# A change to a kernel

A Trainium2 kernel in raw Bass. Each change is traced through the code before it is run; then its result is given, and at the end why.

## The inputs

The reference program's inputs, by name, type and shape:

~~~text
L0_attn_a_x: float32 [8, 512, 128]
L0_attn_a_Wq: float32 [128, 128]
L0_attn_a_Wk: float32 [128, 128]
L0_attn_a_Wv: float32 [128, 128]
L0_attn_a_Wo: float32 [128, 128]
L0_attn_b_W_attn: float32 [384, 128]
L0_attn_b_W_out: float32 [128, 128]
L0_ffn_Ws: float32 [128, 8]
L0_ffn_bs: float32 [8]
L0_ffn_Wg: float32 [8, 128, 344]
L0_ffn_Wu: float32 [8, 128, 344]
L0_ffn_Wd: float32 [8, 344, 128]
L1_attn_a_Wk: float32 [128, 1024]
L1_attn_a_Wv: float32 [128, 1024]
L1_attn_a_Wq: float32 [128, 1024]
L1_attn_a_Wbeta: float32 [128, 16]
L1_attn_a_Wout: float32 [1024, 128]
L1_attn_b_Wq: float32 [128, 128]
L1_attn_b_Wk: float32 [128, 128]
L1_attn_b_Wv: float32 [128, 128]
L1_attn_b_Wp: float32 [128, 128]
L1_attn_b_bp: float32 [128]
L1_attn_b_rel_embed: float32 [256, 128]
L1_ffn_gate_w: float32 [8, 128]
L1_ffn_down_w: float32 [8, 64, 128]
L1_ffn_down_b: float32 [8, 64]
L1_ffn_up_w: float32 [8, 128, 64]
L1_ffn_up_b: float32 [8, 128]
~~~

## The kernel

This version passes the check below. Parts that the changes do not touch are left out, as marked.

~~~python
from contextlib import ExitStack
import concourse.bass as bass
from concourse import mybir
F32 = mybir.dt.float32
BF16 = mybir.dt.bfloat16
ACT = mybir.ActivationFunctionType
ALU = mybir.AluOpType
AX = mybir.AxisListType
P = 128
T = 512
NT = T // P
H = 16
HD = P // H
DM = 64
NC2 = H * DM // P
E = 8
EPS = 1e-5
MASKED = -1e30
Q_PART = [0, 1, 2, 0, 1, 0]
K_PART = [0, 0, 0, 1, 1, 2]
SLOTS = len(Q_PART)
KROWS = SLOTS * HD
G4 = 4
NG = H // G4
BLOCKS = [(0, 0), (0, 1), (0, 2), (0, 3), (1, 1), (1, 2), (1, 3), (3, 3), (2, 2), (2, 3)]
SLOT = {b: n for n, b in enumerate(BLOCKS)}
COLS = len(BLOCKS) * P
JOBS = [[0], [1, 3], [2]]
JOB_AT = [0, 512, 1024]
JOB_N = [512, 512, 256]
LAYERS = ["attn_a", "moe_1", "attn_b", "moe_2", "lin_attn", "adapter_1", "rel_attn", "adapter_2"]
def build(nc, a_x, a_wq, a_wk, a_wv, a_wo, b_wattn, b_wout, m_ws, m_bs, m_wg, m_wu, m_wd,
          l_wk, l_wv, l_wq, l_wbeta, l_wout, r_wq, r_wk, r_wv, r_wp, r_bp, r_rel,
          d_gate, d_dw, d_db, d_uw, d_ub, out):
    B = a_x.shape[0]
    F = m_wg.shape[2]
    FT = [(j * P, min(P, F - j * P)) for j in range((F + P - 1) // P)]
    NF = len(FT)
    BN = d_dw.shape[1]
    KD = E * BN // P
    assert (a_x.shape[1], a_x.shape[2]) == (T, P) and r_rel.shape[0] == 2 * P and 2 * BN == P
    with ExitStack() as ctx:
        def sb(name, shape, dt=F32):
            return ctx.enter_context(nc.sbuf_tensor(name, shape, dt))
        def sem(name):
            return ctx.enter_context(nc.semaphore(name))
        ident = sb("ident", [P, P])
        identb = sb("identb", [P, P], BF16)
        mask_qk = sb("mask_qk", [P, P], BF16)
        mask_kq = sb("mask_kq", [P, P], BF16)
        keep_ge = sb("keep_ge", [P, P])
        ones = sb("ones", [P, P])
        half = sb("half", [P, 1])
        spread_q = sb("spread_q", [P, 3, H // 2, 2, 8, HD], BF16)
        spread_k = sb("spread_k", [P, 3, H // 2, 2, 8, HD], BF16)
# ... lines 56 to 58 left out
        before = sb("before", [P, E, E])
# ... lines 60 to 69 left out
        wd = sb("wd", [P, E, NF, P])
        wk_l = sb("wk_l", [P, H * DM])
        wv_l = sb("wv_l", [P, H * DM])
        wq_l = sb("wq_l", [P, H * DM])
        wbeta = sb("wbeta", [P, H])
        wout_l = sb("wout_l", [P, NC2, P])
        gateT = sb("gateT", [P, E])
        downT = sb("downT", [P, KD, P])
# ... lines 78 to 85 left out
        xn = sb("xn", [P, NT, P])
        xnT = sb("xnT", [P, T])
        values = sb("values", [P, NT, H, HD + 1])
        neg_maxT = sb("neg_maxT", [P, 2, T], BF16)
        WORK = 29800
# ... lines 91 to 105 left out
        NSTAGE = 3 + 1 + 4 + 2 + KD + KD
# ... lines 107 to 120 left out
        IC = 16
# ... lines 122 to 140 left out
        tot, at = part(at, [NT])
        l_qT, at = part(0, [NC2, T])
        l_kT, at = part(at, [NC2, T])
        l_k, at = part(at, [NT, H * DM])
        l_v, at = part(at, [NT, H * DM])
        l_vk, at = part(at, [NT, H * DM])
        l_sq, at = part(at, [2, T])
        l_sqk, at = part(at, [2, 512])
        l_wt, at = part(at, [2, 2, NT, P])
        l_st, at = part(at, [2, NT - 1, P])
        l_tmp, at = part(at, [2, NT, P])
        l_beta, at = part(at, [NT, H])
        l_ssum, at = part(at, [2, NT, H])
        l_rec, at = part(at, [2, NT, H])
        l_inv, at = part(at, [2, NT, H])
# ... lines 156 to 170 left out
        psum = ctx.enter_context(nc.psum_tensor("banks", [P, 8, 512], F32))
        def bank(n):
            return psum[:, n, :]
# ... lines 174 to 245 left out
        l_pq = sem("lin_qk_products")
        l_pn = sem("lin_kv_products")
        l_qk = sem("lin_qk_columns")
        l_kv = sem("lin_kv_rows")
        l_sqr = sem("lin_squares")
        l_ss = sem("lin_square_sums")
        l_sqks = sem("lin_key_squares")
        l_ssk = sem("lin_key_square_sums")
        l_ssc = sem("lin_square_sums_copied")
        l_norm = sem("lin_norms")
# ... lines 256 to 285 left out
        CONSTS = 6 + 2 * SLOTS + 3 + 4
        ROW_JOBS = [(3, 2, 0), (2, 3, 0), (0, 3, 3 * P), (1, 4, 0)]
# ... lines 288 to 305 left out
        lin_loads = [
            (wk_l[:, :], l_wk), (wv_l[:, :], l_wv), (wq_l[:, :], l_wq), (wbeta[:, :], l_wbeta),
            (wout_l[:, :, :], l_wout.rearrange("(c p) d -> p c d", p=P)),
        ]
# ... lines 310 to 320 left out
            def turn(b, last):
                if not last:
                    sp.wait_ge(x_done, 2)
                    sp.dma_start(x_next[:, :, :], x_rows[b + 1]).then_inc(x_in, 16)
                sp.wait_ge(x_done, 16)
                sp.dma_start(out_rows[b], x[:, :, :]).then_inc(x_out, 16)
                sp.wait_ge(ended, 4)
                sp.sem_clear(turn_sems)
                sp.nop().then_inc(started, 1)
                sp.wait_ge(x_out, 16 * b + 16)
                if not last:
                    sp.nop().then_inc(x_free, 1)
            with sp.Fori(0, B - 1) as b:
                turn(b, False)
            turn(B - 1, True)
        def pool_norm(eng, n):
            for t in range(NT):
                eng.wait_ge(normed, 12 * n + (5, 8, 11, 12)[t])
                eng.tensor_tensor(rstd[:, t:t + 1], rstd[:, t:t + 1], half[:, 0:1],
                                  ALU.pow).then_inc(rstd_ok, 1)
        def mask_q(eng, c, n):
            src = q_parts[:, n, 0:T].rearrange("p (t i) -> p i t", t=NT)[:, IC * c:IC * c + IC, :]
            return eng.tensor_tensor(q_masked[c % 2][:, n, :, :].rearrange("p i (t h) -> p i t h", t=NT),
                                     src.unsqueeze(3).to_broadcast([P, IC, NT, H]),
                                     head_of[:, :].unsqueeze(1).unsqueeze(1).to_broadcast([P, IC, NT, H]),
                                     ALU.mult)
        def pool_rel(eng):
            def mask(c):
                if c % 2 == 0:
                    return
                if c == 1:
                    eng.wait_ge(r_shift, 1)
                    eng.wait_ge(a_lo, 6)
                else:
                    eng.wait_ge(r_rel_ok, 2 * (IC // 8) * (c - 1))
                mask_q(eng, c, 1).then_inc(r_qmp, 1)
            mask(1)
            for c in range(P // IC):
                if c + 2 < P // IC:
                    mask(c + 2)
                eng.wait_ge(r_even, IC // 8 * (c + 1))
                for b in (0, 4, 7, 8):
                    v = sc[:, :, b, IC * c:IC * c + IC]
                    eng.affine_select(out=v, in_=v, compare_op=ALU.is_gt, fill=0.0, base=IC * c,
                                      pattern=[[0, H], [1, IC]],
                                      channel_multiplier=-1).then_inc(r_diag, 1)
        def pool_lin(eng):
            eng.wait_ge(xnT_ok, 5)
            eng.memset(l_st[:, :, :, :], 0.0).then_inc(l_zero, 1)
            for i in range(NC2):
                t, c = i // 2, i % 2
                eng.wait_ge(l_kv, i + 1)
                if i >= 2:
                    eng.wait_ge(l_ssk, i - 1)
                k = l_k[:, t, 512 * c:512 * c + 512]
                eng.tensor_tensor(l_sqk[:, i % 2, :], k, k, ALU.mult).then_inc(l_sqks, 1)
            eng.wait_ge(l_bok, 1)
            for c in range(NC2 + 2):
                if c < NC2:
                    eng.wait_ge(l_vks, c + 1)
                    v = l_v[:, :, P * c:P * c + P].rearrange("p t (r d) -> p t r d", r=2)
                    eng.tensor_tensor(v, v, l_beta[:, :, 2 * c:2 * c + 2].unsqueeze(3)
                                      .to_broadcast([P, NT, 2, DM]), ALU.mult).then_inc(l_bv, 1)
                if c >= 2:
                    eng.wait_ge(l_ts, c - 1)
                    eng.wait_ge(l_bv, c - 1)
                    v = l_v[:, :, P * (c - 2):P * (c - 1)]
                    eng.tensor_tensor(v, v, l_tmp[:, c % 2, :, :], ALU.add).then_inc(l_os, 1)
        @block.gpsimd
        def _(eng):
            zeros = [ident, identb, mask_qk, mask_kq, spread_q, spread_k, pick_max, neg_maxT]
            for z in zeros:
                eng.memset(z[...], 0.0).then_inc(zeroed, 1)
            for o in (keep_ge, head_of, pair_of, before, ones):
                eng.memset(o[...], 1.0).then_inc(zeroed, 1)
            eng.memset(half[:, :], -0.5).then_inc(zeroed, 1)
            eng.memset(values[:, :, :, HD:HD + 1], 1.0).then_inc(zeroed, 1)
            eng.wait_ge(zeroed, len(zeros) + 7)
            for m in (ident, identb):
                eng.affine_select(out=m[:, :], in_=m[:, :], compare_op=ALU.not_equal, fill=1.0, base=0,
                                  pattern=[[-1, P]], channel_multiplier=1).then_inc(const, 1)
            eng.affine_select(out=mask_qk[:, :], in_=mask_qk[:, :], compare_op=ALU.is_ge, fill=MASKED, base=0,
                              pattern=[[-1, P]], channel_multiplier=1).then_inc(const, 1)
            eng.affine_select(out=mask_kq[:, :], in_=mask_kq[:, :], compare_op=ALU.is_ge, fill=MASKED, base=0,
                              pattern=[[1, P]], channel_multiplier=-1).then_inc(const, 1)
            eng.affine_select(out=keep_ge[:, :], in_=keep_ge[:, :], compare_op=ALU.is_ge, fill=0.0, base=0,
                              pattern=[[-1, P]], channel_multiplier=1).then_inc(const, 1)
            eng.affine_select(out=before[:, :, :], in_=before[:, :, :], compare_op=ALU.is_gt, fill=0.0, base=0,
                              pattern=[[1, E], [-1, E]], channel_multiplier=0).then_inc(const, 1)
            n_const = 6
            for spread, of_slot in ((spread_q, Q_PART), (spread_k, K_PART)):
                for slot, x_part in enumerate(of_slot):
                    v = spread[:, x_part, :, :, slot, :]
                    eng.affine_select(out=v, in_=v, compare_op=ALU.not_equal, fill=1.0, base=0,
                                      pattern=[[-16, H // 2], [-8, 2], [-1, HD]],
                                      channel_multiplier=1).then_inc(const, 1)
                    n_const += 1
            for p3 in range(3):
                eng.wait_ge(const, n_const)
                eng.affine_select(out=pick_max[:, :, :], in_=pick_max[:, :, :], compare_op=ALU.not_equal,
                                  fill=1.0, base=-G4 * p3, pattern=[[-1, G4], [0, P]],
                                  channel_multiplier=1).then_inc(const, 1)
                n_const += 1
            for tab, n, width in ((head_of, H, HD), (pair_of, 2, DM)):
                eng.affine_select(out=tab[:, :], in_=tab[:, :], compare_op=ALU.is_ge, fill=0.0, base=0,
                                  pattern=[[-width, n]], channel_multiplier=1).then_inc(const, 1)
# ... lines 427 to 445 left out
        def spread_job(w, at):
            return 4 * (at // 2) + 2 * w + at % 2
        def wait_stacked(eng, n, w, at):
            if w == 0:
                eng.wait_ge(a_qst, H // 2 * n + at + 1)
            elif at < 2:
                eng.wait_ge(a_kst, 2 * n + at + 1)
            else:
                eng.wait_ge(a_ksa, (H // 2 - 2) * n + at - 1)
        def spread_bank(n, i):
            return (4 if n == 2 else 3) + i % 4
        def act_norm(eng, n):
            half_T = T // 2
            for i in range(2):
                eng.wait_ge(xn_T, 2 * n + i + 1)
                cols = slice(half_T * i, half_T * i + half_T)
                m = eng.activation(xnT[:, cols], bank(6 + i)[:, cols], ACT.Copy)
            m.then_inc(xnT_ok, 1)
        def act_parts(eng, n, scale):
            eng.wait_ge(a_proj, 3 * n + 1)
            eng.activation(qk_part(0, 0), bank(0), ACT.Copy, scale=scale).then_inc(a_hi, 1)
            eng.wait_ge(a_proj, 3 * n + 2)
            eng.activation(qk_part(1, 0), bank(1), ACT.Copy).then_inc(a_hi, 1)
            for w in range(2):
                eng.wait_ge(a_res, 2 * n + w + 1)
                eng.activation(qk_part(w, 1), res[:, w, :], ACT.Copy).then_inc(a_mid, 1)
        def act_stack(eng, n, w, at):
            i = spread_job(w, at)
            eng.wait_ge(a_spread, H * n + i + 1)
            eng.activation((q_st, k_st)[w][:, at, :], bank(spread_bank(n, i)),
                           ACT.Copy).then_inc((a_qst, a_ksa)[w], 1)
        def group_columns(eng, n, G, bk):
            eng.wait_ge(a_pv, H * n + G4 * (G + 1))
            if G >= 1:
                eng.wait_ge(a_rows, NG * n + G)
            eng.activation(xnT[:, :], bank(bk), ACT.Copy).then_inc(a_cols, 1)
        def act_attn(eng, n, scale):
            act_parts(eng, n, scale)
# ... lines 484 to 489 left out
            def max_rows(G):
                eng.wait_ge(a_maxT, NG * n + G + 1)
                if G >= 2:
                    eng.wait_ge(a_s2, 3 * (H * n + G4 * (G - 1)))
                eng.activation(neg_maxT[0:3 * G4, G % 2, :], bank(6 + G % 2)[0:3 * G4, 0:T // 2].bitcast(BF16),
                               ACT.Copy).then_inc(a_mrow, 1)
# ... lines 496 to 508 left out
            eng.wait_ge(a_oT, n + 1)
            eng.activation(xnT[:, :], bank(0), ACT.Copy).then_inc(a_oTs, 1)
        def act_moe(eng, n):
            eng.wait_ge(m_lgd, n + 1)
            eng.activation(ex[:, :, :], lgd[:, :, :], ACT.Exp).then_inc(m_ex, 1)
            for i in range(E * NF):
                w = FT[i % NF][1]
                eng.wait_ge(m_g, E * NF * n + i + 1)
                if i >= 2:
                    eng.wait_ge(m_h, E * NF * n + i - 1)
                eng.activation(silu[0:w, i % 2, :], bank(i % 2)[0:w, :], ACT.Silu).then_inc(m_silu, 1)
        def act_lin(eng):
            eng.wait_ge(l_bz, 1)
            eng.activation(l_beta[:, :, :], bank(6)[:, 0:NT * H].rearrange("p (t h) -> p t h", t=NT),
                           ACT.Exp, scale=-1.0).then_inc(l_be, 1)
            for i in range(2 * NC2):
                dst = (l_qT, l_kT)[i % 2][:, i // 2, :]
                eng.wait_ge(l_pq, i + 1)
                eng.activation(dst, bank(i % 2), ACT.Copy).then_inc(l_qk, 1)
                if i % 2 == 0:
                    eng.wait_ge(l_qk, i + 1)
                    if i >= 4:
                        eng.wait_ge(l_ss, i // 2 - 1)
                    eng.activation(l_sq[:, i // 2 % 2, :], dst, ACT.Square).then_inc(l_sqr, 1)
            eng.wait_ge(l_ssc, 1)
            eng.activation(l_inv[:, :, :, :], l_ssum[:, :, :, :], ACT.Sqrt).then_inc(l_norm, 1)
            def columns(c):
                eng.wait_ge(l_oT, c + 1)
                eng.activation(l_kT[:, c, :], bank(6 + c % 2), ACT.Copy).then_inc(l_oTs, 1)
            for c in range(NC2):
                eng.wait_ge(l_stp, c + 1)
                if c >= 2:
# ... lines 541 to 543 left out
                for r in range(2):
                    own = slice(DM * r, DM * r + DM)
                    i = eng.activation(l_st[own, c % 2, :, own],
                                       bank(2 + c % 2)[own, 0:(NT - 1) * P].rearrange("p (u d) -> p u d", d=P)[:, :, own],
                                       ACT.Copy)
                i.then_inc(l_sts, 1)
                if c >= 2:
                    columns(c - 2)
            columns(NC2 - 2)
            columns(NC2 - 1)
        def act_adapter(eng, n):
            eng.wait_ge(d_lgs, n + 1)
            eng.activation(d_ex[:, :], d_lg[:, :], ACT.Exp, bias=d_negm[:, 0:1],
                           accum_out=d_z[:, 0:1]).then_inc(d_exs, 1)
            for k in range(KD):
                eng.wait_ge(d_dn, KD * n + k + 1)
                eng.activation(d_hid[:, k, :], bank(k), ACT.Gelu, bias=down_b[:, k:k + 1]).then_inc(d_hs, 1)
            eng.wait_ge(d_wTp, n + 1)
            eng.activation(d_wT[0:E, :], bank(5)[0:E, 0:P], ACT.Copy).then_inc(d_wTs, 1)
        def act_rel(eng):
# ... lines 564 to 581 left out
            def exps(h):
                at = {0: 0, 1: P, 2: 3 * P, 3: 6 * P}
                if h >= 2:
                    eng.wait_ge(r_pT, 3 * (h - 1))
                for n, (t, bk, col) in enumerate(ROW_JOBS):
                    eng.wait_ge(r_max, 4 * h + (3 if n == 1 else n + 1))
                    eng.activation(r_prob[:, h % 2, at[t]:at[t] + (t + 1) * P],
                                   bank(bk)[:, col:col + (t + 1) * P], ACT.Exp,
                                   bias=r_neg_max[:, h % 2, t:t + 1]).then_inc(r_p, 1)
            def columns(h):
                for j in range(2):
                    eng.wait_ge(r_pT, 3 * h + j + 1)
                    if h >= 2:
                        eng.wait_ge(a_pv, 2 * H + h - 1)
                    eng.activation(r_probT[:, h % 2, JOB_AT[j]:JOB_AT[j] + JOB_N[j]],
                                   bank(5 + (3 * h + j) % 2)[:, 0:JOB_N[j]], ACT.Copy).then_inc(r_pTa, 1)
# ... lines 598 to 605 left out
            eng.wait_ge(a_oT, 3)
            eng.activation(xnT[:, :], bank(0), ACT.Copy).then_inc(a_oTs, 1)
        @block.scalar
        def _(eng):
# ... lines 610 to 629 left out
        def pe_norm(eng, n):
            for t in range(NT):
                eng.wait_ge(xn_ok, 4 * n + t + 1)
                m = eng.transpose(bank(6 + t // 2)[:, P * t:P * t + P], xn[:, t, :], ident[:, :])
                if t % 2 == 1:
                    m.then_inc(xn_T, 1)
        def pe_project(eng, n, w):
            eng.wait_ge(xnT_ok, (0, 2, 6)[n] + 1)
            eng.matmul(bank(0), w[:, 0, :], xnT[:, :], start=True, stop=True).then_inc(a_proj, 1)
            eng.matmul(bank(1), w[:, 1, :], xnT[:, :], start=True, stop=True).then_inc(a_proj, 1)
            for t in range(NT):
                m = eng.matmul(bank(2)[:, P * t:P * t + P], xnT[:, P * t:P * t + P], w[:, 2, :],
                               start=True, stop=True)
            m.then_inc(a_proj, 1)
# ... lines 644 to 657 left out
        def weigh_columns(eng, bk, h, p_cols):
            row = 32 * (h % G4)
            for s in range(NT):
                at = P * SLOT[(s, s)]
                m = eng.matmul(bank(bk)[row:row + HD + 1, P * s:T], values[:, s, h, :],
                               p_cols[:, h % 2, at:at + T - P * s], start=(s == 0), stop=(s == NT - 1))
            m.then_inc(a_pv, 1)
        def group_rows(eng, n, G, bk):
            eng.wait_ge(a_cols, NG * n + G + 1)
            for t in range(NT):
                m = eng.transpose(bank(bk)[:, P * t:P * t + P], xnT[:, P * t:P * t + P], ident[:, :])
            m.then_inc(a_rows, 1)
        def pe_out(eng, n, w, bias):
            eng.wait_ge(a_o, NG * (n + 1))
            for t in range(NT):
                m = eng.transpose(bank(0)[:, P * t:P * t + P], xn[:, t, :], ident[:, :])
            m.then_inc(a_oT, 1)
            eng.wait_ge(a_oTs, n + 1)
            for t in range(NT):
                o = bank(1 + t // 2)[:, P * (t % 2):P * (t % 2) + P]
                m = eng.matmul(o, xnT[:, P * t:P * t + P], w[:, 3, :], start=True, stop=bias is None)
                if bias is not None:
                    m = eng.matmul(o, ones[0:1, 0:P], bias, start=False, stop=True)
                if t % 2 == 1:
                    m.then_inc(a_y, 1)
        def rows_of(G):
            return ([[(hh, 3, 0)] for hh in range(G4)] + [[(hh, 2, 0)] for hh in range(G4)] +
                    [[(r, t, 0), (r + 2, t, (t + 1) * P)] for t in (1, 0) for r in range(2)])
        NROW = len(rows_of(0))
        AHEAD = 7
        def stacked(st, h, cols):
            r = h % 2
            return st[64 * r:64 * r + KROWS, h // 2, cols]
        def pe_attn(eng, n, w):
# ... lines 692 to 708 left out
            def max_columns(G):
                eng.wait_ge(a_mparts, NG * n + G + 1)
                if G == 0:
                    wait_stacked(eng, n, 1, H // 2 - 1)
                if G >= 2:
                    eng.wait_ge(a_o, NG * n + G - 1)
                for t in range(NT):
                    m = eng.transpose(bank(6 + G % 2)[0:3 * G4, P // 2 * t:P // 2 * (t + 1)].bitcast(BF16),
                                      max_part[:, G % 2, t, 0:3 * G4], identb[:, :])
                m.then_inc(a_maxT, 1)
            def score_columns(h):
# ... lines 720 to 722 left out
                for j in range(3):
# ... lines 724 to 726 left out
                    for s in JOBS[j]:
                        N = T - P * s
# ... lines 729 to 736 left out
            def weigh(h):
                G, hh = h // G4, h % G4
                eng.wait_ge(a_prob, 3 * (H * n + h + 1))
                weigh_columns(eng, 6 + G % 2, h, prob)
# ... lines 741 to 747 left out
            for h in range(H):
                G = h // G4
# ... lines 750 to 758 left out
                if h >= 1:
                    weigh(h - 1)
            weigh(H - 1)
            group_rows(eng, n, NG - 1, 6 + (NG - 1) % 2)
            pe_out(eng, n, w, None)
        def pe_moe(eng, n):
            eng.wait_ge(experts_in, 16 * len(expert_loads))
            eng.wait_ge(xnT_ok, 2 * n + 2)
            for t in range(NT):
                eng.matmul(bank(6)[:, E * t:E * t + E], xnT[:, P * t:P * t + P], ws[:, :], start=True, stop=False)
                m = eng.matmul(bank(6)[:, E * t:E * t + E], ones[0:1, 0:P], bs_row[:, :], start=False, stop=True)
            m.then_inc(m_logit, 1)
            def down(e):
                eng.wait_ge(m_h, NF * (E * n + e + 1))
                if e >= 2:
                    eng.wait_ge(m_acc, E * n + e - 1)
                for t in range(NT):
                    for j, (_, w) in enumerate(FT):
                        m = eng.matmul(bank(4 + e % 2)[:, P * t:P * t + P],
                                       hidden[0:w, e % 2, j, P * t:P * t + P], wd[0:w, e, j, :],
                                       start=(j == 0), stop=(j == NF - 1))
                m.then_inc(m_y, 1)
            for e in range(E):
                for j, (f0, w) in enumerate(FT):
                    i = NF * e + j
                    if i >= 2:
                        eng.wait_ge(m_silu, E * NF * n + i - 1)
                    eng.matmul(bank(i % 2)[0:w, :], wg[:, e, f0:f0 + w], xnT[:, :],
                               start=True, stop=True).then_inc(m_g, 1)
                    if i >= 2:
                        eng.wait_ge(m_h, E * NF * n + i - 1)
                    eng.matmul(bank(2 + i % 2)[0:w, :], wu[:, e, f0:f0 + w], xnT[:, :],
                               start=True, stop=True).then_inc(m_u, 1)
                if e >= 1:
                    down(e - 1)
            down(E - 1)
        def pe_lin(eng):
            eng.wait_ge(lin_in, 16 * len(lin_loads))
            eng.wait_ge(xnT_ok, 5)
            for t in range(NT):
                m = eng.matmul(bank(6)[:, H * t:H * t + H], xnT[:, P * t:P * t + P], wbeta[:, :],
                               start=True, stop=True)
            m.then_inc(l_bz, 1)
            def sum_squares(i):
                eng.wait_ge(l_sqr, i + 1)
                for t in range(NT):
                    at = H * t + 2 * i
                    m = eng.matmul(bank(5)[:, at:at + 2], l_sq[:, i % 2, P * t:P * t + P], pair_of[:, :],
                                   start=True, stop=True)
                m.then_inc(l_ss, 1)
            for i in range(2 * NC2):
                if i >= 2:
                    eng.wait_ge(l_qk, i - 1)
                eng.matmul(bank(i % 2), (wq_l, wk_l)[i % 2][:, P * (i // 2):P * (i // 2) + P], xnT[:, :],
                           start=True, stop=True).then_inc(l_pq, 1)
                if i >= 2:
                    eng.wait_ge(l_kv, i - 1)
                t, c = (i % 8) // 2, i % 2
                eng.matmul(bank(2 + i % 2), xnT[:, P * t:P * t + P],
                           (wk_l, wv_l)[i // 8][:, 512 * c:512 * c + 512], start=True, stop=True).then_inc(l_pn, 1)
                if i % 2 == 1:
                    sum_squares(i // 2)
            def scores(c):
                for r in range(2):
                    h = 2 * c + r
                    if h >= 2:
                        eng.wait_ge(l_wts, h - 1)
                    else:
                        eng.wait_ge(l_qk, 2 * NC2)
                    for t in range(NT):
                        m = eng.matmul(bank(r)[:, P * t:P * t + P], l_kT[64 * r:64 * r + 64, c, P * t:P * t + P],
                                       l_qT[64 * r:64 * r + 64, c, P * t:P * t + P], start=True, stop=True)
                    m.then_inc(l_sc, 1)
            def states(c):
                eng.wait_ge(l_vks, c + 1)
                if c >= 2:
                    eng.wait_ge(l_sts, c - 1)
                else:
                    eng.wait_ge(l_kv, 2 * NC2)
                for u in range(NT - 1):
                    m = eng.matmul(bank(2 + c % 2)[:, P * u:P * u + P], l_k[:, u + 1, P * c:P * c + P],
                                   l_vk[:, u + 1, P * c:P * c + P], start=True, stop=True)
                m.then_inc(l_stp, 1)
            def outputs(c):
                eng.wait_ge(l_wts, 2 * c + 2)
                eng.wait_ge(l_sums, c + 1)
                if c >= 2:
                    eng.wait_ge(l_ts, c - 1)
                else:
                    eng.wait_ge(l_ssc, 1)
                for t in range(NT):
                    o = bank(4 + c % 2)[:, P * t:P * t + P]
                    for r in range(2):
                        m = eng.matmul(o[:, DM * r:DM * r + DM], l_wt[:, c % 2, r, t, :],
                                       l_vk[:, t, P * c + DM * r:P * c + DM * r + DM],
                                       start=(r == 0), stop=(t == NT - 1 and r == 1), skip_group_check=True)
                    if t < NT - 1:
                        m = eng.matmul(o, l_qT[:, c, P * t:P * t + P], l_st[:, c % 2, t, :],
                                       start=False, stop=True, skip_group_check=True)
                m.then_inc(l_o, 1)
            def transposes(c):
                eng.wait_ge(l_os, c + 1)
                if c >= 2:
                    eng.wait_ge(l_oTs, c - 1)
                for t in range(NT):
                    m = eng.transpose(bank(6 + c % 2)[:, P * t:P * t + P], l_v[:, t, P * c:P * c + P], ident[:, :])
                m.then_inc(l_oT, 1)
            for c in range(NC2 + 3):
                if c < NC2:
                    scores(c)
                    states(c)
                if 1 <= c <= NC2:
                    outputs(c - 1)
                if c >= 3:
                    transposes(c - 3)
            eng.wait_ge(l_oTs, NC2)
            for t in range(NT):
                for c in range(NC2):
                    m = eng.matmul(bank(t // 2)[:, P * (t % 2):P * (t % 2) + P], l_kT[:, c, P * t:P * t + P],
                                   wout_l[:, c, :], start=(c == 0), stop=(c == NC2 - 1))
                if t % 2 == 1:
                    m.then_inc(l_y, 1)
        def pe_adapter(eng, n):
            eng.wait_ge(xnT_ok, (6, 8)[n])
            for k in range(KD):
                eng.matmul(bank(k), downT[:, k, :], xnT[:, :], start=True, stop=True).then_inc(d_dn, 1)
                if k == 0:
                    eng.wait_ge(d_pool, n + 1)
                    eng.matmul(bank(6)[:, 0:E], pool_rep[:, :], gateT[:, :], start=True,
                               stop=True).then_inc(d_gate_ok, 1)
            eng.wait_ge(d_ws, n + 1)
            eng.transpose(bank(5)[0:E, 0:P], d_w[:, :], ident[:, :]).then_inc(d_wTp, 1)
            eng.wait_ge(d_wTs, n + 1)
            eng.wait_ge(d_hs, KD * (n + 1))
# ... lines 893 to 900 left out
        def pe_rel(eng, w):
# ... lines 902 to 926 left out
            def qk(h, j):
# ... lines 928 to 937 left out
                for s in JOBS[j]:
                    N = T - P * s
# ... lines 940 to 945 left out
            def rows(h):
                eng.wait_ge(r_sum, 3 * (h + 1))
                for i, (t, bk, col) in enumerate(ROW_JOBS):
                    if h >= 1 and i != 2:
                        eng.wait_ge(r_p, 4 * (h - 1) + (1, 3, 3, 4)[i])
                    for s in range(t + 1):
                        m = eng.transpose(bank(bk)[:, col + P * s:col + P * s + P], sc[:, h, SLOT[(s, t)], :],
                                          ident[:, :])
                    if i != 1:
                        m.then_inc(r_sT, 1)
            def columns(h, j):
# ... lines 957 to 969 left out
                for b in range(first, first + JOB_N[j] // P):
                    s, t = BLOCKS[b]
                    m = eng.transpose(bank(5 + k % 2)[:, P * (b - first):P * (b - first) + P],
                                      r_prob[:, h % 2, at[t] + P * s:at[t] + P * s + P], ident[:, :])
                m.then_inc(r_pT, 1)
            def weigh(h):
                G, hh = h // G4, h % G4
                eng.wait_ge(r_pTa, 2 * h + 2)
                eng.wait_ge(r_pTv, h + 1)
                if hh == 0 and G >= 1:
                    eng.wait_ge(a_cols, 2 * NG + G)
                weigh_columns(eng, 7, h, r_probT)
# ... lines 982 to 1002 left out
        def _(eng):
            eng.wait_ge(loaded, 16 * len(loads))
            eng.wait_ge(const, CONSTS)
            for n in range(NSTAGE):
                m = eng.transpose(bank(n // 4)[:, P * (n % 4):P * (n % 4) + P], stage[:, n, :], ident[:, :])
                if n % 4 == 3 or n == NSTAGE - 1:
                    m.then_inc(stage_T, 1)
            eng.transpose(bank(6)[:, 0:E], stage_gate[0:E, :], ident[0:E, 0:E]).then_inc(stage_T, 1)
            eng.wait_ge(weights, 6)
            with eng.Fori(0, B) as b:
# ... lines 1013 to 1031 left out
        def _(eng):
            steps = [0]
            def link(ins):
                steps[0] += 1
                ins.then_inc(step, 1)
                eng.wait_ge(step, steps[0])
            def flat(n):
                return bank(n).rearrange("p (t d) -> p t d", t=NT)
            def norm(n, rest_of_x=None):
# ... lines 1041 to 1043 left out
                for seen, what, t in ((0, "stats", 0), (0, "stats", 1), (1, "mean", 0), (0, "stats", 2),
# ... lines 1045 to 1052 left out
                    if what == "stats":
                        m = eng.bn_stats(stats[:, t, :], src[:, t, :])
                    elif what == "mean":
                        m = eng.bn_aggr(moments[:, t, :], stats[:, t, :])
                    else:
                        m = eng.tensor_scalar(rstd[:, t:t + 1], moments[:, t, 1:2], EPS, None, ALU.add)
                    m.then_inc(normed, 1)
                for t in range(NT):
# ... lines 1061 to 1063 left out
            def add_to_x(bk, done, n, src=x):
                def half(i):
                    eng.wait_ge(done, 2 * n + i + 1)
                    tiles = slice(2 * i, 2 * i + 2)
                    eng.tensor_tensor(x[:, tiles, :], src[:, tiles, :],
                                      bank(bk + i)[:, 0:2 * P].rearrange("p (t d) -> p t d", t=2),
                                      ALU.add).then_inc(x_done, 1)
                half(0)
                return lambda: half(1)
            def parts_of_qk(n, scale):
                for w in range(2):
# ... lines 1075 to 1088 left out
            def stack_k(n, at):
                i = spread_job(1, at)
                eng.wait_ge(a_spread, H * n + i + 1)
                eng.tensor_copy(k_st[:, at, :], bank(spread_bank(n, i))).then_inc(a_kst, 1)
            def heads_out(n, G, bk, inv):
                eng.wait_ge(a_rows, NG * n + G + 1)
                o = bank(bk).rearrange("p (t h d) -> p t h d", t=NT, h=G4)
                link(eng.reciprocal(inv[:, G % 2, :, :].unsqueeze(3), o[:, :, :, HD:HD + 1]))
                eng.tensor_tensor(
                    xn[:, :, HD * G4 * G:HD * G4 * (G + 1)].rearrange("p t (h d) -> p t h d", h=G4),
                    o[:, :, :, 0:HD], inv[:, G % 2, :, :].unsqueeze(3).to_broadcast([P, NT, G4, HD]),
                    ALU.mult).then_inc(a_o, 1)
            def attn(n, scale):
                parts_of_qk(n, scale)
                def row_max(G, jobs):
                    for i in jobs:
                        k = NROW * (NG * n + G) + i
                        eng.wait_ge(a_s1, k + 1)
                        job = rows_of(G)[i]
                        hh, t, _ = job[0]
                        src = bank((NROW * G + i) % 3)[:, 0:len(job) * (t + 1) * P]
                        src = src.rearrange("p (h k) -> p h k", h=len(job))
                        hs = slice(hh, hh + 2 * len(job) - 1, 2)
                        eng.tensor_reduce(neg_max[:, G % 2, t, hs], src, AX.X, ALU.max,
                                          negate=True).then_inc(a_max, 1)
                def split_max(G):
                    b = G % 2
                    eng.wait_ge(a_max, NROW * (NG * n + G + 1))
                    hi, mid, lo = (max_part[:, b, :, G4 * p:G4 * p + G4] for p in range(3))
                    link(eng.tensor_copy(hi, neg_max[:, b, :, :]))
                    link(eng.tensor_tensor(max_res[:, b, :, :], neg_max[:, b, :, :], hi, ALU.subtract))
                    link(eng.tensor_copy(mid, max_res[:, b, :, :]))
                    eng.tensor_tensor(lo, max_res[:, b, :, :], mid, ALU.subtract).then_inc(a_mparts, 1)
# ... lines 1122 to 1138 left out
            def moe(n):
                eng.wait_ge(m_logit, n + 1)
                link(eng.tensor_copy(lg[:, :, :], bank(6)[:, 0:NT * E].rearrange("p (t e) -> p t e", t=NT)))
                link(eng.tensor_reduce(top[:, :], lg[:, :, :], AX.X, ALU.max))
                eng.tensor_tensor(lgd[:, :, :], lg[:, :, :], top[:, :].unsqueeze(2).to_broadcast([P, NT, E]),
                                  ALU.subtract).then_inc(m_lgd, 1)
                mine = lg[:, :, :].unsqueeze(3).to_broadcast([P, NT, E, E])
                other = lg[:, :, :].unsqueeze(2).to_broadcast([P, NT, E, E])
                link(eng.tensor_tensor(eq[:, :, :, :], other, mine, ALU.is_equal))
                link(eng.tensor_tensor(eq[:, :, :, :], eq[:, :, :, :],
                                       before[:, :, :].unsqueeze(1).to_broadcast([P, NT, E, E]), ALU.mult))
                link(eng.tensor_tensor(gt[:, :, :, :], other, mine, ALU.is_gt))
                link(eng.tensor_tensor(gt[:, :, :, :], gt[:, :, :, :], eq[:, :, :, :], ALU.add))
                link(eng.tensor_reduce(rank[:, :, :], gt[:, :, :, :], AX.X, ALU.add))
                eng.wait_ge(m_ex, n + 1)
                link(eng.scalar_tensor_tensor(out=mix[:, :, :], in0=rank[:, :, :], scalar=2.0, in1=ex[:, :, :],
                                              op0=ALU.is_lt, op1=ALU.mult))
                link(eng.tensor_reduce(tot[:, :], mix[:, :, :], AX.X, ALU.add))
                link(eng.reciprocal(tot[:, :], tot[:, :]))
                eng.tensor_tensor(mix[:, :, :], mix[:, :, :], tot[:, :].unsqueeze(2).to_broadcast([P, NT, E]),
                                  ALU.mult).then_inc(m_mix, 1)
                def add(e):
                    eng.wait_ge(m_y, E * n + e + 1)
                    if e == 0:
                        eng.wait_ge(m_mix, n + 1)
                    else:
                        eng.wait_ge(m_acc, E * n + e)
                    for t in range(NT):
                        i = eng.scalar_tensor_tensor(out=x[:, t, :], in0=bank(4 + e % 2)[:, P * t:P * t + P],
                                                     scalar=mix[:, t, e:e + 1], in1=x[:, t, :],
                                                     op0=ALU.mult, op1=ALU.add)
                    i.then_inc(m_acc, 1)
                    if e == E - 1:
                        eng.wait_ge(m_acc, E * (n + 1))
                        eng.nop().then_inc(x_done, 2)
                for e in range(E):
                    for j, (_, w) in enumerate(FT):
                        i = NF * e + j
                        eng.wait_ge(m_u, E * NF * n + i + 1)
                        eng.wait_ge(m_silu, E * NF * n + i + 1)
                        if e >= 2:
                            eng.wait_ge(m_y, E * n + e - 1)
                        eng.tensor_tensor(hidden[0:w, e % 2, j, :], silu[0:w, i % 2, :], bank(2 + i % 2)[0:w, :],
                                          ALU.mult).then_inc(m_h, 1)
                    if e >= 1:
                        add(e - 1)
                add(E - 1)
            def lin():
                eng.wait_ge(l_be, 1)
                link(eng.tensor_scalar(l_beta[:, :, :], l_beta[:, :, :], 1.0, None, ALU.add))
                eng.reciprocal(l_beta[:, :, :], l_beta[:, :, :]).then_inc(l_bok, 1)
                for i in range(2 * NC2):
                    t, c = (i % 8) // 2, i % 2
                    eng.wait_ge(l_pn, i + 1)
                    eng.tensor_copy((l_k, l_v)[i // 8][:, t, 512 * c:512 * c + 512], bank(2 + i % 2))\
                       .then_inc(l_kv, 1)
                    if 1 <= i <= NC2:
                        j = i - 1
                        eng.wait_ge(l_sqks, j + 1)
                        eng.tensor_reduce(l_ssum[:, 1, j // 2, 8 * (j % 2):8 * (j % 2) + 8],
                                          l_sqk[:, j % 2, :].rearrange("p (h d) -> p h d", d=DM), AX.X,
                                          ALU.add).then_inc(l_ssk, 1)
                eng.wait_ge(l_ss, NC2)
                eng.tensor_copy(l_ssum[:, 0, :, :].rearrange("p t h -> p (t h)"),
                                bank(5)[:, 0:NT * H]).then_inc(l_ssc, 1)
                eng.wait_ge(l_norm, 1)
                eng.wait_ge(l_ssc, 1)
                eng.wait_ge(l_ssk, NC2)
                link(eng.tensor_scalar(l_inv[:, :, :, :], l_inv[:, :, :, :], 1e-18, None, ALU.max))
                link(eng.reciprocal(l_rec[:, :, :, :], l_inv[:, :, :, :]))
                link(eng.tensor_tensor(l_rec[:, :, :, :], l_rec[:, :, :, :], l_ssum[:, :, :, :], ALU.mult))
                link(eng.tensor_tensor(l_inv[:, :, :, :], l_inv[:, :, :, :], l_rec[:, :, :, :], ALU.add))
                link(eng.tensor_scalar(l_inv[:, :, :, :], l_inv[:, :, :, :], 0.5, None, ALU.mult))
                link(eng.tensor_scalar(l_inv[:, :, :, :], l_inv[:, :, :, :], 1e-12, None, ALU.max))
                link(eng.reciprocal(l_inv[:, :, :, :], l_inv[:, :, :, :]))
                link(eng.tensor_scalar(l_inv[:, 0, :, :], l_inv[:, 0, :, :], float(DM) ** -0.5, None, ALU.mult))
                eng.wait_ge(l_kv, 2 * NC2)
                def scale_values(c):
                    src = l_v[:, :, P * c:P * c + P].rearrange("p t (r d) -> p t r d", r=2)
                    dst = l_vk[:, :, P * c:P * c + P].rearrange("p t (r d) -> p t r d", r=2)
                    eng.tensor_tensor(dst, src,
                                      l_inv[:, 1, :, 2 * c:2 * c + 2].unsqueeze(3).to_broadcast([P, NT, 2, DM]),
                                      ALU.mult).then_inc(l_vks, 1)
                def mask_scores(c):
                    for r in range(2):
                        h = 2 * c + r
                        eng.wait_ge(l_sc, h + 1)
                        if c >= 2:
                            eng.wait_ge(l_o, c - 1)
                        eng.tensor_tensor(l_wt[:, c % 2, r, :, :], flat(r),
                                          keep_ge[:, :].unsqueeze(1).to_broadcast([P, NT, P]),
                                          ALU.mult).then_inc(l_wts, 1)
                def sum_states(c):
                    eng.wait_ge(l_sts, c + 1)
                    s = [l_st[:, c % 2, u, :] for u in range(NT - 1)]
                    link(eng.tensor_tensor(s[1], s[1], s[2], ALU.add))
                    eng.tensor_tensor(s[0], s[0], s[1], ALU.add).then_inc(l_sums, 1)
                def scale_out(c):
                    eng.wait_ge(l_o, c + 1)
                    if c >= 2:
                        eng.wait_ge(l_os, c - 1)
                    o = bank(4 + c % 2).rearrange("p (t r d) -> p t r d", t=NT, r=2)
                    dst = l_tmp[:, c % 2, :, :].rearrange("p t (r d) -> p t r d", r=2)
                    eng.tensor_tensor(dst, o,
                                      l_inv[:, 0, :, 2 * c:2 * c + 2].unsqueeze(3).to_broadcast([P, NT, 2, DM]),
                                      ALU.mult).then_inc(l_ts, 1)
                scale_values(0)
                scale_values(1)
                for c in range(NC2):
                    mask_scores(c)
                    if c + 2 < NC2:
                        scale_values(c + 2)
                    sum_states(c)
                    if c >= 1:
                        scale_out(c - 1)
                scale_out(NC2 - 1)
                return add_to_x(0, l_y, 0)
            def adapter(n):
                eng.wait_ge(xnT_ok, (6, 8)[n])
                link(eng.tensor_reduce(pooled[:, 0:1], xnT[:, :], AX.X, ALU.add))
                eng.tensor_scalar(pool_rep[:, :], ones[:, :], pooled[:, 0:1], 1.0 / T, ALU.mult,
                                  ALU.mult).then_inc(d_pool, 1)
                eng.wait_ge(d_gate_ok, n + 1)
                link(eng.tensor_copy(d_lg[:, :], bank(6)[:, 0:E]))
                eng.tensor_reduce(d_negm[:, 0:1], d_lg[:, :], AX.X, ALU.max, negate=True).then_inc(d_lgs, 1)
                mine = d_lg[:, :].unsqueeze(2).to_broadcast([P, E, E])
                other = d_lg[:, :].unsqueeze(1).to_broadcast([P, E, E])
                link(eng.tensor_tensor(d_eq[:, :, :], other, mine, ALU.is_equal))
                link(eng.tensor_tensor(d_eq[:, :, :], d_eq[:, :, :], before[:, :, :], ALU.mult))
                link(eng.tensor_tensor(d_gt[:, :, :], other, mine, ALU.is_gt))
                link(eng.tensor_tensor(d_gt[:, :, :], d_gt[:, :, :], d_eq[:, :, :], ALU.add))
                link(eng.tensor_reduce(d_rank[:, :], d_gt[:, :, :], AX.X, ALU.add))
                eng.wait_ge(d_exs, n + 1)
                link(eng.scalar_tensor_tensor(out=d_w[:, :], in0=d_rank[:, :], scalar=2.0, in1=d_ex[:, :],
                                              op0=ALU.is_lt, op1=ALU.mult))
                link(eng.tensor_reduce(d_s[:, 0:1], d_w[:, :], AX.X, ALU.add))
                link(eng.scalar_tensor_tensor(out=d_s[:, 0:1], in0=d_z[:, 0:1], scalar=1e-8, in1=d_s[:, 0:1],
                                              op0=ALU.mult, op1=ALU.add))
                link(eng.reciprocal(d_s[:, 0:1], d_s[:, 0:1]))
                eng.tensor_scalar(d_w[:, :], d_w[:, :], d_s[:, 0:1], None, ALU.mult).then_inc(d_ws, 1)
                eng.wait_ge(d_ws, n + 1)
                link(eng.tensor_scalar(d_w4[:, :], d_w[:, 0:E:2], pair_of[:, 0:1], None, ALU.mult))
                link(eng.scalar_tensor_tensor(out=d_w4[:, :], in0=d_w[:, 1:E:2], scalar=pair_of[:, 1:2],
                                              in1=d_w4[:, :], op0=ALU.mult, op1=ALU.add))
                for k in range(KD):
                    i = eng.tensor_scalar(d_up[:, k, :], upT[:, k, :], d_w4[:, k:k + 1], None, ALU.mult)
                i.then_inc(d_ups, 1)
                return add_to_x(4, d_y, n)
            def rel():
                parts_of_qk(2, float(HD) ** -0.5)
                def mask(c):
                    if c == 0:
                        eng.wait_ge(r_shift, 1)
                        eng.wait_ge(a_lo, 6)
                    if c >= 2:
                        eng.wait_ge(r_rel_ok, 2 * (IC // 8) * (c - 1))
                    mask_q(eng, c, 0).then_inc(r_qm, 1)
                    if c % 2 == 0:
                        mask_q(eng, c, 1).then_inc(r_qm, 1)
# ... lines 1298 to 1313 left out
                eng.wait_ge(r_diag, 4 * (P // IC))
                def add(h, j):
                    k = 3 * h + j
                    eng.wait_ge(r_main, k + 1)
                    b = JOB_AT[j] // P
                    v = sc[:, h, b:b + JOB_N[j] // P, :].rearrange("p b i -> p (b i)")
                    eng.tensor_tensor(v, v, bank(k % 2)[:, 0:JOB_N[j]], ALU.add).then_inc(r_sum, 1)
                def row_max(h):
                    for i, (t, bk, col) in enumerate(ROW_JOBS):
                        eng.wait_ge(r_sT, 3 * h + (1, 2, 2, 3)[i])
                        eng.tensor_reduce(r_neg_max[:, h % 2, t:t + 1], bank(bk)[:, col:col + (t + 1) * P], AX.X,
                                          ALU.max, negate=True).then_inc(r_max, 1)
                def column(h):
                    eng.wait_ge(r_pT, 3 * h + 3)
                    if h >= 2:
                        eng.wait_ge(a_pv, 2 * H + h - 1)
                    eng.tensor_copy(r_probT[:, h % 2, JOB_AT[2]:JOB_AT[2] + JOB_N[2]],
                                    bank(5 + (3 * h + 2) % 2)[:, 0:JOB_N[2]]).then_inc(r_pTv, 1)
                for i in range(H + 2):
                    if i < H:
                        add(i, 0)
                        add(i, 1)
                    if 1 <= i <= H:
                        row_max(i - 1)
                    if i < H:
                        add(i, 2)
                    if i >= 2:
                        column(i - 2)
# ... lines 1342 to 1390 left out
_INS = ['L0_attn_a_x', 'L0_attn_a_Wq', 'L0_attn_a_Wk', 'L0_attn_a_Wv', 'L0_attn_a_Wo', 'L0_attn_b_W_attn',
# ... lines 1392 to 1395 left out
def kernel(**inputs):
# ... lines 1397 to 1402 left out
    for name in _INS:
        a = _np.ascontiguousarray(inputs[name])
        arrays[f"in_{name}_dram"] = a
        args.append(nc.dram_tensor(f"in_{name}_dram", a.shape, _mybir.dt.from_np(a.dtype), kind="ExternalInput").ap())
    shape = arrays["in_L0_attn_a_x_dram"].shape
    args.append(nc.dram_tensor("out_0_dram", shape, _mybir.dt.float32, kind="ExternalOutput").ap())
# ... lines 1409 to 1412 left out
~~~

## The check

Each version is built for the chip and then run in the instruction-level simulator with its race detector on. The run must end, and the outputs must be finite and agree with the reference within bounds. A version can fail by a data race, a semaphore race, a deadlock, NaN or inf, wrong values, a read of memory that it has not written, or a refusal by the build. The simulator fills memory that was never written with NaN and refuses most reads of bytes that still belong to an earlier tile.

## Change 1, to the kernel above

~~~diff
--- before.py
+++ after.py
@@ -368,11 +368,11 @@
             eng.wait_ge(xnT_ok, 5)
             eng.memset(l_st[:, :, :, :], 0.0).then_inc(l_zero, 1)
             for i in range(NC2):
-                t, c = i // 2, i % 2
-                eng.wait_ge(l_kv, i + 1)
+                half, t = i // NT, i % NT
+                eng.wait_ge(l_kv, NC2 + i + 1)
                 if i >= 2:
                     eng.wait_ge(l_ssk, i - 1)
-                k = l_k[:, t, 512 * c:512 * c + 512]
+                k = l_k[:, t, 512 * half:512 * half + 512]
                 eng.tensor_tensor(l_sqk[:, i % 2, :], k, k, ALU.mult).then_inc(l_sqks, 1)
             eng.wait_ge(l_bok, 1)
             for c in range(NC2 + 2):
@@ -806,18 +806,31 @@
                     m = eng.matmul(bank(5)[:, at:at + 2], l_sq[:, i % 2, P * t:P * t + P], pair_of[:, :],
                                    start=True, stop=True)
                 m.then_inc(l_ss, 1)
+            def key_rows(i):
+                eng.wait_ge(l_kv, NC2 + i - 1)
+                half, t = i // NT, i % NT
+                eng.wait_ge(l_qk, 2 * NT * (half + 1))
+                for u in range(NT):
+                    m = eng.transpose(bank(2 + i % 2)[:, P * u:P * u + P],
+                                      l_kT[:, NT * half + u, P * t:P * t + P], ident[:, :])
+                m.then_inc(l_pn, 1)
             for i in range(2 * NC2):
                 if i >= 2:
                     eng.wait_ge(l_qk, i - 1)
                 eng.matmul(bank(i % 2), (wq_l, wk_l)[i % 2][:, P * (i // 2):P * (i // 2) + P], xnT[:, :],
                            start=True, stop=True).then_inc(l_pq, 1)
-                if i >= 2:
-                    eng.wait_ge(l_kv, i - 1)
-                t, c = (i % 8) // 2, i % 2
-                eng.matmul(bank(2 + i % 2), xnT[:, P * t:P * t + P],
-                           (wk_l, wv_l)[i // 8][:, 512 * c:512 * c + 512], start=True, stop=True).then_inc(l_pn, 1)
+                if i < NC2:
+                    if i >= 2:
+                        eng.wait_ge(l_kv, i - 1)
+                    t, c = i // 2, i % 2
+                    eng.matmul(bank(2 + i % 2), xnT[:, P * t:P * t + P], wv_l[:, 512 * c:512 * c + 512],
+                               start=True, stop=True).then_inc(l_pn, 1)
+                elif i % 2 == 1:
+                    key_rows((i - NC2) // 2)
                 if i % 2 == 1:
                     sum_squares(i // 2)
+            for i in range(NT, 2 * NT):
+                key_rows(i)
             def scores(c):
                 for r in range(2):
                     h = 2 * c + r
@@ -1187,17 +1200,23 @@
                 eng.wait_ge(l_be, 1)
                 link(eng.tensor_scalar(l_beta[:, :, :], l_beta[:, :, :], 1.0, None, ALU.add))
                 eng.reciprocal(l_beta[:, :, :], l_beta[:, :, :]).then_inc(l_bok, 1)
-                for i in range(2 * NC2):
-                    t, c = (i % 8) // 2, i % 2
+                def reduce_keys(j):
+                    half, t = j // NT, j % NT
+                    eng.wait_ge(l_sqks, j + 1)
+                    eng.tensor_reduce(l_ssum[:, 1, t, 8 * half:8 * half + 8],
+                                      l_sqk[:, j % 2, :].rearrange("p (h d) -> p h d", d=DM), AX.X,
+                                      ALU.add).then_inc(l_ssk, 1)
+                for i in range(NC2):
                     eng.wait_ge(l_pn, i + 1)
-                    eng.tensor_copy((l_k, l_v)[i // 8][:, t, 512 * c:512 * c + 512], bank(2 + i % 2))\
+                    eng.tensor_copy(l_v[:, i // 2, 512 * (i % 2):512 * (i % 2) + 512], bank(2 + i % 2))\
                        .then_inc(l_kv, 1)
-                    if 1 <= i <= NC2:
-                        j = i - 1
-                        eng.wait_ge(l_sqks, j + 1)
-                        eng.tensor_reduce(l_ssum[:, 1, j // 2, 8 * (j % 2):8 * (j % 2) + 8],
-                                          l_sqk[:, j % 2, :].rearrange("p (h d) -> p h d", d=DM), AX.X,
-                                          ALU.add).then_inc(l_ssk, 1)
+                for i in range(NC2):
+                    half, t = i // NT, i % NT
+                    eng.wait_ge(l_pn, NC2 + i + 1)
+                    eng.tensor_copy(l_k[:, t, 512 * half:512 * half + 512], bank(2 + i % 2)).then_inc(l_kv, 1)
+                    if i >= 1:
+                        reduce_keys(i - 1)
+                reduce_keys(NC2 - 1)
                 eng.wait_ge(l_ss, NC2)
                 eng.tensor_copy(l_ssum[:, 0, :, :].rearrange("p t h -> p (t h)"),
                                 bank(5)[:, 0:NT * H]).then_inc(l_ssc, 1)
~~~

### Trace

1. Hunks in the diff's order.
 - `pool_lin`: the key-square loop takes `half, t = i // NT, i % NT`, waits `l_kv` at `NC2 + i + 1`, and reads `l_k[:, t, 512 * half:...]` into `l_sqk[:, i % 2]`.
 - `pe_lin`: new `key_rows(i)` transposes `l_kT` blocks into bank 2 or 3 and increments `l_pn`. The row products shrink to the eight for `l_v`, and four `key_rows` run after the loop.
 - `lin`: `l_v` is copied first, then `l_k`; `reduce_keys` writes `l_ssum[:, 1, t, 8 * half:...]`. `l_kv`, `l_ssk` and `l_sqks` are touched.

2. Constants: NT = 4, NC2 = 8, 2*NC2 = 16. `l_pn` had 16 increments; now it has 8 from values and 8 from `key_rows`. `l_kv` gets 8 + 8, `l_sqks` and `l_ssk` 8 each. The totals that `turn` clears and that `states` and `scale_values` wait for (`l_kv` 16) are unchanged.

3. Is every `key_rows` run exactly once, in order? In the loop, odd i from 9 gives `(i - NC2) // 2`: 9→0, 11→1, 13→2, 15→3. The tail gives 4 to 7. The vector side copies key i after `l_pn >= 9 + i`, from bank `2 + i % 2`, the bank that `key_rows(i)` fills. Increment and copy match one to one.

4. Are the transposed bytes written? ACT writes `l_kT[:, i // 2, :]` at odd i and increments `l_qk` to i + 1. Half 0 reads chunks 0 to 3; chunk 3 is step 7, count 8, and the wait is `2 * NT * (half + 1)` = 8. Half 1 reads chunks 4 to 7; chunk 7 is step 15, count 16, and the wait is 16. ACT is a strict FIFO queue by the Trainium skill's PSUM page, and all `l_qk` increments come from its copies, so the count covers every needed chunk.

5. Is the content right? `l_kT[:, c, :]` holds key features 128c to 128c+127 in partitions and tokens in the free dimension. Transposing columns P*t to P*t+127 gives tokens of tile t in partitions and 128 features. With c = 4*half + u, placed at column 128u, the bank holds features 512*half to 512*half+511 of tile t. The destination is `l_k[:, t, 512 * half:512 * half + 512]`. For i = 5: half 1, t 1, features 512 to 1023. It is the same key product with the operand roles exchanged, then a transpose of fp32 data with the fp32 `ident` into the fp32 bank, so values agree up to rounding. Each output is 128 columns, four to a 2 KiB bank, legal for one bank.

6. Can a transpose overwrite a bank still being read? `key_rows(0)` writes bank 2; the last occupant is value product 6, whose copy makes `l_kv` 7; the wait is 8 + 0 - 1 = 7. `key_rows(1)`, bank 3, waits 8, the copy of product 7. `key_rows(2)` waits 9, the copy of key 0 from bank 2. `key_rows(7)` waits 14, the copy of key 5 from bank 3. The following user, `states(0)`, waits `l_kv` 16, and `states(1)` comes behind it on the same queue. No bank conflict results. Bits in the bank do not matter, since every `states` matmul has `start=True` and the regions do not accumulate.

7. Does the reordered PE queue deadlock? At i = 9, `key_rows(0)` stands before `sum_squares(4)`. It needs `l_qk` 8, hence ACT step 7, whose products are all queued by PE i = 7; step 6 also needs `l_ss` 2, given by `sum_squares(1)` at i = 3. It needs `l_kv` 7, given by vector copies of values that wait only on `l_pn` and the earlier `l_be`. At i = 13, `key_rows(2)` needs key copy 0, for which `l_pn` 9 came at i = 11 or earlier. At i = 15, `key_rows(3)` needs key copy 1, which precedes `reduce_keys(0)`. In the tail, `l_qk` 16 needs ACT step 15; step 14 asks `l_ss` 6, given at PE i = 11. Nothing waits forward.

8. Does the vector–Pool pair cycle? Vector: copy 0, copy 1, reduce 0, copy 2, reduce 1, and so on, then reduce 7. Pool square 0 waits `l_kv` 9 (copy 0); square 2 waits `l_kv` 11 (copy 2) and `l_ssk` 1 (reduce 0, before copy 2). Square 7 waits `l_kv` 16 and `l_ssk` 6; reduce 6 runs after copy 7 and needs square 6, which needs copy 6 and reduce 4. Reduce 7 then needs square 7. Each dependence points backwards. The `l_sqk` slot i % 2 is rewritten only after reduce i - 2, by that same `l_ssk` wait.

9. Are the norm indices right? Half i covers 512 columns, which is 8 heads of 64; `l_ssum[:, 1, t, 8 * half:8 * half + 8]` is [token tile, heads 0–7 or 8–15]. All 4 × 2 pieces are written for j = 0 to 7.

10. ACT's `Sqrt` reads all of `l_ssum` but waits only `l_ssc`. Now reduce 7 stands directly before the `l_ssc` copy, where copies used to stand between. Can ACT see a stale key sum? Both are vector instructions on one strict FIFO queue, and the Trainium skill's VectorE page describes a flush of the pipe between successive operations. It warns that this flush is no data-visibility fence for a consumer on the same engine without a semaphore. Here the consumer is on ACT and waits for the completion increment of the later instruction, after a copy that itself takes time. `moe`'s `add(e)` signals four writes by the last one's increment in the same way. The later vector reads of `l_ssum` are behind `wait_ge(l_ssk, NC2)` anyway. This closes on queue order plus the completion increment.

11. `l_v` is now written earlier; could its workspace bytes still belong to an earlier layer? The first write follows `l_pn` 1, behind PE's `xnT_ok` 5, behind the third norm of `x`. The final `moe` addition feeding that `x` itself follows the experts' products, their masks and mixes. The same gate stood before the first write of `l_k`. The tail of `part` is partly left out, and no size changes.

12. Later hazards: Pool scales `l_v` in place only after `l_vks`, which vector issues after `l_kv` 16. ACT's `columns(c)` overwrites `l_kT` after `l_oT`, incremented by PE transposes far behind `key_rows`; matmuls complete in program order by the Trainium skill's TensorE page.

13. Names: local `half` in `pool_lin`, `pe_lin` and `lin` shadows the [P, 1] tensor only there; `pool_norm` still uses the outer one, and `add_to_x` has its own function. No stale closure arises. Pool touches only SBUF in its hunk.

14. Parts of `act_lin`, `norm` and `part` are left out and are not relied on for a fault. The riskiest new access is the `key_rows` read of `l_kT`, closed by `eng.wait_ge(l_qk, 2 * NT * (half + 1))`; next is the bank reuse, closed by `eng.wait_ge(l_kv, NC2 + i - 1)`. No failing step was found, so the forecast is a pass.

Verdict before the run: it passes the check (chance of passing: 91 in 100).

### Result

The version passed the check. It also gave the right result on a Trainium2 chip.

## Why change 1 passed

A near version failed with a data race:

~~~text
PsumBankConflict: PSUM bank conflict (core 0): PE WRITE(banks) and the earlier DVE READ(banks) both use PSUM bank 2, partitions 0-31, and nothing orders them: the earlier instruction is DVE instruction #401 and engine PE is only synchronized with DVE instructions through #400.
Prior Instruction I-6498 : DVE TensorCopy wait:S[lin_kv_products]>=7 out=[dt.float32@work_set+15360:[[29800, 128], [1, 512]]] in=[dt.float32@banks_set+1024:[[4096, 128], [1, 512]]]  update:S[lin_kv_rows]++1
[cut]
~~~

From that version to this one:

~~~diff
--- before.py
+++ after.py
@@ -808,6 +808,5 @@
                 m.then_inc(l_ss, 1)
             def key_rows(i):
-                if i >= 2:
-                    eng.wait_ge(l_kv, NC2 + i - 1)
+                eng.wait_ge(l_kv, NC2 + i - 1)
                 half, t = i // NT, i % NT
                 eng.wait_ge(l_qk, 2 * NT * (half + 1))
~~~

The change sends transposed keys into banks 2 and 3, which the value products have just used. The easiest place to break is the first `key_rows` call. `key_rows(0)` runs at i = 9 and writes bank 2. The last value product there is i = 6, whose `tensor_copy` into `l_v` raises `l_kv` to 7.

The line that keeps this right is `eng.wait_ge(l_kv, NC2 + i - 1)`, which asks for 7 at i = 0. The last earlier `l_kv` wait on PE, at i = 7, asks only for 6.

The near version had `if i >= 2:` around that wait. Its message names the pair: a PE write and a DVE read of bank 2. The DVE instruction waits for `lin_kv_products` >= 7, which is value copy 6, instruction #401. PE is synchronized only through #400, which matches copy 5 and `l_kv` 6. The other wait, `eng.wait_ge(l_qk, 2 * NT * (half + 1))`, concerns ACT's copies and says nothing about DVE.

`key_rows(1)` on bank 3 needs 8 in the same way, but no run shows that pair failing. The deciding rule comes from the message and from the Trainium skill's page on PSUM: two engines must not touch one bank and quadrant unordered. This version passed the check and was right on a chip. No run of the near version on a chip is shown.

The trace in hindsight. Step 6 decided it: `key_rows(0)` waits for 7 and `key_rows(1)` for 8, and the first of these is exactly the order whose lack stopped the near version. Step 14 ranked the `l_kT` read above this bank reuse, although it named both closing lines.

Step 11 is false in "behind the third norm of `x`": `eng.wait_ge(xnT_ok, 5)` is the fifth norm, since `lin_attn` is the fifth layer. Its conclusion about the earlier write of `l_v` stands.

The recounts in steps 3 to 9 agree with the code. The pass settles, for the race detector, the doubt of step 10 over `Sqrt` behind `l_ssc`. Steps 2 and 11 touched `turn_sems` and `part`, which are partly left out.

To carry over. When a new producer takes over a PSUM bank from a loop that has ended, check that its first use of each bank waits for the copy of that loop's last result there. A guard such as `if i >= 2`, on a bank and quadrant that another engine used before, is safe only when another wait or a barrier already orders that earlier use, as `eng.wait_ge(xnT_ok, 5)` does for the first value products.
